# A change to a kernel

A Trainium2 kernel in Tile for eight cores. Each change is traced through the code before it is run; then its result is given, and at the end why.

## The inputs

From the reference program:

~~~python
kernel_name = 'mk_macaron_d1_jaxref_r2_db6366'
~~~

The reference program's inputs, by name, type and shape, before any split over the cores:

~~~text
L0_attn_x: bfloat16 [4, 2048, 512]
L0_attn_norm_w: bfloat16 [512]
L0_attn_W_in: bfloat16 [512, 2048]
L0_attn_conv_w: bfloat16 [1024, 1, 4]
L0_attn_conv_b: bfloat16 [1024]
L0_attn_W_x: bfloat16 [1024, 33]
L0_attn_w_dt: bfloat16 [1024]
L0_attn_b_dt: bfloat16 [1024]
L0_attn_A_log: bfloat16 [1024, 16]
L0_attn_D_param: bfloat16 [1024]
L0_attn_W_out: bfloat16 [1024, 512]
L0_ffn_weight: bfloat16 [512, 512]
L0_ffn_bias: bfloat16 [512]
~~~

## The kernel

This version passes the check below. Lines that stand in the diff are not repeated here, as marked.

~~~python
# ... lines 1 to 3 stand in the diff
    CoreAddress,
    get_dma_mask_from_physical,
    logical_to_physical_core_id,
)
F32 = mybir.dt.float32
BF = mybir.dt.bfloat16
# ... lines 10 to 25 stand in the diff
    return {
        "L0_attn_x": (pair, None, None),
        "L0_attn_conv_w": ("hbm", None, None),
        "L0_attn_conv_b": ("hbm",),
        "L0_attn_W_x": ("hbm", None),
        "L0_attn_w_dt": ("hbm",),
        "L0_attn_b_dt": ("hbm",),
        "L0_attn_A_log": ("hbm", None),
        "L0_attn_D_param": ("hbm",),
    }
def phys(arm, r):
    return logical_to_physical_core_id(arm.logical - arm.logical % 8 + r, arm.node_id_4)
def route(arm, r):
    tgt = phys(arm, r)
    ca = CoreAddress.from_physical(tgt)
    return dict(
        pid=ca.pnc,
        routing_id=ca.rid,
        dma_engine_mask=get_dma_mask_from_physical(int(arm) % 128, tgt),
    )
def n_engines(arm, src, dst):
    return bin(get_dma_mask_from_physical(phys(arm, src), phys(arm, dst))).count("1")
def kernel(tc, ins, outs):
    nc = tc.nc
    out = outs[0]
# ... lines 51 to 97 stand in the diff
        w_in = ins["L0_attn_W_in"]
        for part in range(2):
            SY.dma_start(
                out=win[:, :, part * 512:(part + 1) * 512],
# ... lines 102 to 425 stand in the diff
~~~

## The check

Each version is built for the chip and then run in the instruction-level simulator with its race detector on. The run must end, and the outputs must be finite and agree with the reference within bounds. A version can fail by a data race, a semaphore race, a deadlock, NaN or inf, wrong values, a read of memory that it has not written, or a refusal by the build. The simulator fills memory that was never written with NaN and refuses most reads of bytes that still belong to an earlier tile. Tile gives a tile its slot at its first write; tiles of one tag take their slots in the order in which the code first writes them, while other ready work may be reordered; a deadlock over slots is found when the kernel is built.

## Change 1, to the kernel above

~~~diff
--- before.py
+++ after.py
@@ -1,3 +1,4 @@
+import contextlib
 from concourse import mybir
 import concourse.bass as bass
 from concourse.libnrt import (
@@ -10,16 +11,17 @@
 AF = mybir.ActivationFunctionType
 ALU = mybir.AluOpType
 AX = mybir.AxisListType
+EngineType = mybir.EngineType
 POOL = mybir.EngineType.Pool
 SP = mybir.EngineType.SP
-T = 2048
 DM = 512
 NST = 16
-S = 256
-H = S // 2
-NCH = T // S
-NTB = S // 128
-NTT = H // 128
+SIZES = [256, 512, 512, 512, 256]
+START = [sum(SIZES[:i]) for i in range(len(SIZES))]
+NCH = len(SIZES)
+NA = 10
+DVE_EVERY = 10
+ROUND = 1048576.0
 G8 = [list(range(8))]
 def input_shard_spec():
     pair = ("core_a", "core_b")
@@ -51,47 +53,42 @@
     V, G, ACT, PE, SY = nc.vector, nc.gpsimd, nc.scalar, nc.tensor, nc.sync
     x_in = ins["L0_attn_x"]
     half = SY.partition_id() % 2
-    import contextlib
-    stack = contextlib.ExitStack()
-    with stack:
-        pool = lambda name, bufs, **k: stack.enter_context(
-            tc.tile_pool(name=name, bufs=bufs, **k)
-        )
+    with contextlib.ExitStack() as stack:
+        def pool(name, bufs, **k):
+            return stack.enter_context(tc.tile_pool(name=name, bufs=bufs, **k))
         cst = pool("cst", 1)
-        lnd = pool("lnd", 1)
         w1 = pool("w1", 1)
         w2 = pool("w2", 2)
         w3 = pool("w3", 3)
-        abuf = pool("abuf", 10)
-        psb = pool("psb", 3, space=bass.MemoryType.PSUM)
-        psy = pool("psy", 2, space=bass.MemoryType.PSUM)
-        psg = pool("psg", 3, space=bass.MemoryType.PSUM)
+        w6 = pool("w6", 6)
+        abuf = pool("abuf", NA)
+        cbuf = pool("cbuf", 14)
+        dbuf = pool("dbuf", 10)
+        psb = pool("psb", 2, space=bass.MemoryType.PSUM)
+        psy = pool("psy", 1, space=bass.MemoryType.PSUM)
+        psg = pool("psg", 2, space=bass.MemoryType.PSUM)
         dr = pool("dr", 1, space=bass.MemoryType.DRAM)
-        def gps(dt=F32):
-            return psg.tile([128, 512], F32, name="gps", tag="gps") if dt == F32 else psg.tile(
-                [128, 4, 128], BF, name="gpsb", tag="gps"
+        stack.enter_context(
+            tc.manual_schedule(
+                engines={EngineType.PE, EngineType.DVE, EngineType.Activation, EngineType.Pool, EngineType.SP}
             )
-        ident = cst.tile([128, 128], BF, name="ident")
-        G.memset(ident[:], 1.0)
-        G.affine_select(
-            out=ident[:], in_=ident[:], pattern=[[1, 128]], compare_op=ALU.is_equal,
-            fill=0.0, base=0, channel_multiplier=-1,
         )
-        ones = cst.tile([128, 128], BF, name="ones")
-        G.memset(ones[:], 1.0)
-        ones32 = cst.tile([128, 128], F32, name="ones32")
-        G.memset(ones32[:], 1.0)
-        mhalf = cst.tile([128, 1], F32, name="mhalf")
-        G.memset(mhalf[:], -0.5)
+        def gps():
+            return psg.tile([128, 512], F32, name="gps", tag="gps")
+        def gpsb():
+            return psg.tile([128, 4, 128], BF, name="gpsb", tag="gps")
+        def act_copy(o, i, **k):
+            ACT.activation(o, i, AF.Copy, **k)
+        x_tiles = {}
+        def load_x(c):
+            for i in range(SIZES[c] // 256):
+                xt = w2.tile([128, DM], BF, name="xt", tag=f"xt{i}")
+                off = half * (SIZES[c] // 2) + (START[c] + i * 128)
+                SY.dma_start(out=xt[:], in_=x_in[0, bass.ds(off, 128), :])
+                x_tiles[c, i] = xt
+        load_x(0)
         wtile = cst.tile([128, 4, DM], BF, name="wtile")
         SY.dma_start(out=wtile[:], in_=ins["L0_ffn_weight"][:, :].rearrange("(m p) k -> p m k", p=128))
-        x_tiles = {}
-        def load_x(c):
-            for i in range(NTT):
-                xt = w2.tile([128, DM], BF, name="xt", tag="xt")
-                SY.dma_start(out=xt[:], in_=x_in[0, bass.ds(half * H + (c * S + i * 128), 128), :])
-                x_tiles[c, i] = xt
-        load_x(0)
         fbias = cst.tile([1, DM], BF, name="fbias")
         SY.dma_start(out=fbias[:], in_=ins["L0_ffn_bias"][:].unsqueeze(0))
         win = cst.tile([128, 4, 1024], BF, name="win")
@@ -102,324 +99,486 @@
                 in_=w_in[:, bass.ds(half * 512 + part * 1024, 512)].rearrange("(k p) n -> p k n", p=128),
             )
         vecs = cst.tile([128, 4, 8], BF, name="vecs")
-        for i, nm in enumerate(["conv_b", "w_dt", "b_dt", "D_param", "norm_w"]):
+        for i, nm in enumerate(["norm_w", "conv_b", "w_dt", "b_dt", "D_param"]):
             SY.dma_start(
                 out=vecs[:, :, i:i + 1],
                 in_=ins["L0_attn_" + nm][:].rearrange("(b p o) -> p b o", p=128, o=1),
             )
         cw = cst.tile([128, 4, 4], BF, name="cw")
         SY.dma_start(out=cw[:], in_=ins["L0_attn_conv_w"][:, 0, :].rearrange("(b p) k -> p b k", p=128))
-        wxr = cst.tile([128, 4, 33], BF, name="wxr")
-        SY.dma_start(out=wxr[:], in_=ins["L0_attn_W_x"][:, :].rearrange("(b p) k -> p b k", p=128))
+        wx = cst.tile([128, 4, 33], BF, name="wx")
+        SY.dma_start(out=wx[:], in_=ins["L0_attn_W_x"][:, :].rearrange("(b p) k -> p b k", p=128))
         alog = cst.tile([128, 4, NST], BF, name="alog")
         SY.dma_start(out=alog[:], in_=ins["L0_attn_A_log"][:, :].rearrange("(b p) k -> p b k", p=128))
         wout = cst.tile([128, 8, DM], BF, name="wout")
         SY.dma_start(out=wout[:], in_=ins["L0_attn_W_out"][:, :].rearrange("(b p) k -> p b k", p=128))
-        V.tensor_scalar(fbias[:], fbias[:], 0.5, None, ALU.mult)
+        ident = cst.tile([128, 128], BF, name="ident")
+        G.memset(ident[:], 1.0)
+        G.affine_select(
+            out=ident[:], in_=ident[:], pattern=[[1, 128]], compare_op=ALU.is_equal,
+            fill=0.0, base=0, channel_multiplier=-1,
+        )
+        mhalf = cst.tile([128, 2], F32, name="mhalf")
+        G.memset(mhalf[:], -0.5)
+        ones = cst.tile([1, 128], BF, name="ones")
+        G.memset(ones[:], 1.0)
+        id32 = cst.tile([128, 128], F32, name="id32")
+        G.tensor_copy(id32[:], ident[:])
+        halo = cst.tile([128, 4, 3], BF, name="halo")
+        G.memset(halo[:], 0.0)
+        state = cst.tile([128, NST, 4], F32, name="state")
         vec32 = cst.tile([128, 4, 8], F32, name="vec32")
-        V.tensor_copy(vec32[:, :, 0:5], vecs[:, :, 0:5])
         cw32 = cst.tile([128, 4, 4], F32, name="cw32")
-        V.tensor_copy(cw32[:], cw[:])
+        aneg = cst.tile([128, 4, NST], F32, name="aneg")
+        cdiag = cst.tile([128, 4, 4, 128], BF, name="cdiag")
+        ddiag = cst.tile([128, 4, 128], BF, name="ddiag")
+        wdT = cst.tile([128, 4, DM], BF, name="wdT")
         def vec(i, b):
             return vec32[:, b, i:i + 1]
-        wxp = cst.tile([128, 4, 33], BF, name="wxp")
-        V.memset(wxp[:], 0.0)
-        V.tensor_copy(wxp[:, :, 0:16], wxr[:, :, 17:33])
-        V.tensor_copy(wxp[:, :, 32:33], wxr[:, :, 0:1])
-        aneg = cst.tile([128, 4, NST], F32, name="aneg")
-        ACT.activation(aneg[:], alog[:], AF.Exp)
-        V.tensor_scalar(aneg[:], aneg[:], -1.0, None, ALU.mult)
-        cdiag = cst.tile([128, 4, 4, 128], BF, name="cdiag")
-        ddiag = cst.tile([128, 4, 128], BF, name="ddiag")
-        for b in range(4):
-            for k in range(4):
-                V.tensor_scalar(cdiag[:, b, k, :], ident[:], cw32[:, b, k:k + 1], None, ALU.mult)
-            V.tensor_scalar(ddiag[:, b, :], ident[:], vec(3, b), None, ALU.mult)
-            V.tensor_scalar(win[:, b, :], win[:, b, :], vec(4, b), None, ALU.mult)
-        halo = cst.tile([128, 4, 3], BF, name="halo")
-        V.memset(halo[:], 0.0)
-        state = cst.tile([128, 4, NST], F32, name="state")
-        V.memset(state[:], 0.0)
-        xall = [lnd.tile([128, 2, 4, H], BF, name=f"xall{c}") for c in range(NCH)]
-        yall = [lnd.tile([128, 8, H], BF, name=f"yall{c}") for c in range(NCH)]
-        rland = [lnd.tile([33, S], F32, name=f"rland{c}") for c in range(NCH)]
-        bland = [lnd.tile([128, NTB, NST], F32, name=f"bland{c}") for c in range(NCH)]
-        oland = [dr.tile([8, H, DM], BF, name=f"oland{c}") for c in range(NCH)]
-        cdram = [dr.tile([NST, S], BF, name=f"cdram{c}") for c in range(NCH)]
+        XMAX = max(SIZES) // 2
+        xall = [cst.tile([128, 2, 4, XMAX], BF, name=f"xall{c}") for c in range(2)]
+        yall = [cst.tile([128, 8, SIZES[c] // 2], BF, name=f"yall{c}") for c in range(NCH)]
+        bland = [cst.tile([128, SIZES[c] // 128, 33], F32, name=f"bland{c}") for c in range(NCH)]
+        oland = [dr.tile([8, SIZES[c] // 2, DM], BF, name=f"oland{c}") for c in range(NCH)]
+        cdram = [dr.tile([NST, SIZES[c]], BF, name=f"cdram{c}") for c in range(NCH)]
         cc = stack.enter_context(
             tc.collective(
                 replica_groups=G8,
-                shared_outs=[t[:] for t in xall + yall + rland + bland + oland],
+                shared_outs=[t[:] for t in xall + yall + bland + oland],
                 sems=4 * NCH,
             )
         )
-        def rsqrt(dst, src, eps):
-            G.tensor_scalar(dst, src, eps, None, ALU.add)
-            G.tensor_tensor(dst, dst, mhalf[:], ALU.pow)
-        def stats(src):
-            st = w3.tile([128, 6], F32, name="st", tag="st")
-            V.bn_stats(st[:], src)
-            mv = w3.tile([128, 2], F32, name="mv", tag="mv")
-            V.bn_aggr(mv[:], st[:])
-            r = w3.tile([128, 2], F32, name="rs", tag="rs")
-            rsqrt(r[:, 0:1], mv[:, 1:2], 1e-5)
-            return mv, r
-        def quant(xm, r, eng):
-            x3 = xm.rearrange("p (b k) -> p b k", k=32)
-            sc = w2.tile([128, 3, 16], F32, name="qs", tag="qs")
-            am, s, inv = sc[:, 0, :], sc[:, 1, :], sc[:, 2, :]
-            V.tensor_reduce(am, x3, AX.X, ALU.max, apply_absolute_value=True)
-            if r is not None:
-                V.tensor_scalar(am, am, r, None, ALU.mult)
-            V.tensor_scalar(s, am, 1.0 / 7.5, 1e-30, ALU.mult, ALU.max)
-            V.reciprocal(inv, s)
-            if r is not None:
-                V.tensor_scalar(inv, inv, r, None, ALU.mult)
-            vv = w1.tile([128, 16, 32], F32, name="qv", tag="qv")
-            eng.tensor_tensor(vv[:], x3, inv.unsqueeze(2).to_broadcast([128, 16, 32]), ALU.mult)
-            mm = w1.tile([128, 16, 32], F32, name="qm", tag="qm")
-            ACT.activation(mm[:], vv[:], AF.Abs, scale=1048576.0)
-            eng.tensor_scalar(mm[:], mm[:], 1048576.0, None, ALU.max)
-            eng.tensor_tensor(vv[:], vv[:], mm[:], ALU.add)
-            q = w1.tile([128, 16, 32], BF, name="qq", tag="qq")
-            eng.tensor_tensor(q[:], vv[:], mm[:], ALU.subtract)
-            xd = w2.tile([128, 16, 32], BF, name="xd", tag="xd")
-            eng.tensor_tensor(xd[:], q[:], s.unsqueeze(2).to_broadcast([128, 16, 32]), ALU.mult)
-            return xd[:].rearrange("p b k -> p (b k)")
-        def transpose4(dst, src, evac):
-            p = gps(BF)
-            for k in range(4):
-                PE.transpose(p[:, k, :], src[:, k * 128:(k + 1) * 128], ident[:])
-            evac(dst, p[:])
-        def act_copy(o, i):
-            ACT.activation(o, i, AF.Copy)
-        wdT = cst.tile([128, 4, DM], BF, name="wdT")
-        for m in range(4):
-            xm = w2.tile([128, DM], F32, name="xm", tag="xm")
-            V.tensor_copy(xm[:], wtile[:, m, :])
-            wd = quant(xm[:], None, V)
-            transpose4(
-                wdT[:, :, m * 128:(m + 1) * 128], wd,
-                lambda o, i: ACT.activation(o, i, AF.Copy, scale=0.5),
-            )
-        def ffn(xd, res_bf):
-            xdT = w2.tile([128, 4, 128], BF, name="xdT", tag="xdT")
-            transpose4(xdT[:], xd, act_copy)
-            p = gps()
-            PE.matmul(p[:], ident[:], res_bf, start=True, stop=False)
-            PE.matmul(p[:], ones[0:1, :], fbias[:], start=False, stop=False)
-            for k in range(4):
-                PE.matmul(p[:], xdT[:, k, :], wdT[:, k, :], start=False, stop=(k == 3))
-            return p
-        def centred(src, mv):
-            nm = w3.tile([128, 1], F32, name="nm", tag="nm")
-            V.tensor_scalar(nm[:], mv[:, 0:1], -1.0, None, ALU.mult)
-            xm = w2.tile([128, DM], F32, name="xm", tag="xm")
-            ACT.activation(xm[:], src, AF.Identity, bias=nm[:])
-            return xm
         def send(arms_fn, engines=(POOL,)):
             for arm in tc.SwitchCoreId(list(engines), n=128):
                 arms_fn(arm, arm.logical % 8)
+        def quant_steps(xms, rs, res, vp):
+            n = len(xms)
+            sc = [w2.tile([128, 2, 16], F32, name="qs", tag=f"qs{i}") for i in range(n)]
+            x3 = [x[:].rearrange("p (b k) -> p b k", k=32) for x in xms]
+            for i in range(n):
+                V.tensor_reduce(sc[i][:, 0, :], x3[i], AX.X, ALU.max, apply_absolute_value=True)
+            for i in range(n):
+                V.tensor_scalar(
+                    sc[i][:, 0, :], sc[i][:, 0, :], 1.0 / 7.5 if rs is None else rs[i][1], 1e-30, ALU.mult, ALU.max
+                )
+            for i in range(n):
+                V.reciprocal(sc[i][:, 1, :], sc[i][:, 0, :])
+            if rs is not None:
+                for i in range(n):
+                    V.tensor_scalar(sc[i][:, 1, :], sc[i][:, 1, :], rs[i][0], None, ALU.mult)
+            yield 1
+            aa, qq = [], []
+            for i in range(n):
+                vp.tensor_tensor(x3[i], x3[i], sc[i][:, 1, :].unsqueeze(2).to_broadcast([128, 16, 32]), ALU.mult)
+            yield n
+            for i in range(n):
+                aa.append(w1.tile([128, DM], F32, name="aa", tag=f"aa{i}"))
+                ACT.activation(aa[i][:], xms[i][:], AF.Abs, scale=ROUND)
+            yield 1
+            for i in range(n):
+                V.scalar_tensor_tensor(xms[i][:], aa[i][:], ROUND, xms[i][:], ALU.max, ALU.add)
+            for i in range(n):
+                qq.append(w1.tile([128, DM], BF, name="qq", tag=f"qq{i}"))
+                V.scalar_tensor_tensor(qq[i][:], aa[i][:], ROUND, xms[i][:], ALU.max, ALU.subtract, reverse1=True)
+            yield 1
+            for i in range(n):
+                q3 = qq[i][:].rearrange("p (b k) -> p b k", k=32)
+                vp.tensor_tensor(q3, q3, sc[i][:, 0, :].unsqueeze(2).to_broadcast([128, 16, 32]), ALU.mult)
+                res.append(qq[i])
+            yield n
+        def transpose4(src):
+            p = gpsb()
+            for k in range(4):
+                PE.transpose(p[:, k, :], src[:, k * 128:(k + 1) * 128], ident[:])
+            return p
+        def ln_centre(srcs, xms, rs):
+            n = len(srcs)
+            mv = w2.tile([128, 2, 2], F32, name="mv", tag="mv")
+            for i in range(n):
+                st = w2.tile([128, 6], F32, name="st", tag="st")
+                V.bn_stats(st[:], srcs[i])
+                V.bn_aggr(mv[:, i, :], st[:])
+            nm = w2.tile([128, 2], F32, name="nm", tag="nm")
+            V.tensor_scalar(nm[:, 0:n], mv[:, 0:n, 0], -1.0, None, ALU.mult)
+            yield 0
+            r = w2.tile([128, 2, 2], F32, name="rr", tag="rr")
+            G.tensor_scalar(r[:, 0, 0:n], mv[:, 0:n, 1], 1e-5, 1.0, ALU.add, ALU.mult)
+            G.tensor_tensor(r[:, 0, 0:n], r[:, 0, 0:n], mhalf[:, 0:n], ALU.pow)
+            G.tensor_scalar(r[:, 1, 0:n], r[:, 0, 0:n], 1.0 / 7.5, 0.0, ALU.mult, ALU.add)
+            for i in range(n):
+                xm = w1.tile([128, DM], F32, name="xm", tag=f"xm{i}")
+                ACT.activation(xm[:], srcs[i], AF.Identity, bias=nm[:, i:i + 1])
+                xms.append(xm)
+                rs.append((r[:, 0, i:i + 1], r[:, 1, i:i + 1]))
+            yield 2
+        def ffn_steps(xds, residuals, consume):
+            n = len(xds)
+            for i in range(n):
+                p = transpose4(xds[i])
+                yield 1
+                xdT = w1.tile([128, 4, 128], BF, name="xdT", tag=f"xdT{i}")
+                act_copy(xdT[:], p[:])
+                yield 1
+                p = gps()
+                PE.matmul(p[:], ident[:], residuals[i], start=True, stop=False)
+                PE.matmul(p[:], ones[:], fbias[:], start=False, stop=False)
+                for k in range(4):
+                    PE.matmul(p[:], xdT[:, k, :], wdT[:, k, :], start=False, stop=(k == 3))
+                yield 1
+                consume(i, p)
+                yield 0
+        def drain(gen):
+            for _ in gen:
+                pass
         bases = {}
-        st8 = {}
-        def pro1(c, eng):
+        ch_of = {}
+        ctl = dict(block=False, ahead=lambda: 99)
+        def front(c, vp, need):
+            S = SIZES[c]
+            H = S // 2
+            NT, NTB = H // 128, S // 128
+            xts = [x_tiles.pop((c, i)) for i in range(NT)]
+            xms, rs, xds = [], [], []
+            yield from ln_centre([t[:] for t in xts], xms, rs)
+            yield from quant_steps(xms, rs, xds, vp)
+            if c == 0:
+                yield from weights()
+            x1s = []
+            def keep(i, p):
+                x1 = w1.tile([128, DM], BF, name="x1", tag=f"x1{i}")
+                act_copy(x1[:], p[:])
+                x1s.append(x1)
+            yield from ffn_steps(xds, [t[:] for t in xts], keep)
+            mv = w2.tile([128, 2, 2], F32, name="mv2", tag="mv2")
+            for i in range(NT):
+                st = w2.tile([128, 6], F32, name="st", tag="st")
+                V.bn_stats(st[:], x1s[i][:])
+                V.bn_aggr(mv[:, i, :], st[:])
+            yield 0
+            r = w2.tile([128, 2, 2], F32, name="r2", tag="r2")
+            f = w2.tile([128, 2, 4], F32, name="f2", tag="f2")
+            for i in range(NT):
+                G.tensor_scalar(r[:, i, 0:1], mv[:, i, 1:2], 1e-5, 1.0, ALU.add, ALU.mult)
+                G.tensor_scalar(r[:, i, 1:2], mv[:, i, 1:2], 1.0 + 1e-6, 1e-11, ALU.mult, ALU.add)
+                G.tensor_tensor(r[:, i, :], r[:, i, :], mhalf[:], ALU.pow)
+            yield 1
+            for i in range(NT):
+                V.tensor_scalar(f[:, i, 0:2], r[:, i, :], mv[:, i, 0:1], -1.0, ALU.mult, ALU.mult)
+                V.tensor_scalar(f[:, i, 2:3], r[:, i, 0:1], 1.0, None, ALU.add)
+            yield 0
+            xns = []
+            for i in range(NT):
+                xn = w1.tile([128, DM], BF, name="xn", tag=f"xn{i}")
+                ACT.activation(xn[:], x1s[i][:], AF.Identity, scale=r[:, i, 1:2], bias=f[:, i, 1:2])
+                xns.append(xn)
+            yield 1
+            xnT = w1.tile([128, 4, H], BF, name="xnT", tag="xnT")
+            for i in range(NT):
+                p = transpose4(xns[i][:])
+                base = w3.tile([128, DM], BF, name="base", tag=f"base{i}")
+                ACT.activation(base[:], x1s[i][:], AF.Identity, scale=f[:, i, 2:3], bias=f[:, i, 0:1])
+                bases[c, i] = base
+                act_copy(xnT[:, :, i * 128:(i + 1) * 128], p[:])
+                yield 1
             sem = cc.sems[4 * c]
-            xnT = w2.tile([128, 4, H], BF, name="xnT", tag="xnT")
-            for i in range(NTT):
-                xt = x_tiles.pop((c, i))
-                mv, r = stats(xt[:])
-                xm = centred(xt[:], mv)
-                xd = quant(xm[:], r[:, 0:1], eng)
-                p = ffn(xd, xt[:])
-                mv2, r2 = stats(p[:])
-                f = w3.tile([128, 5], F32, name="lnf", tag="lnf")
-                V.scalar_tensor_tensor(f[:, 0:1], r2[:, 0:1], mv2[:, 1:2], r2[:, 0:1], ALU.mult, ALU.mult)
-                rsqrt(f[:, 1:2], f[:, 0:1], 1e-6)
-                V.tensor_scalar(f[:, 2:3], f[:, 1:2], r2[:, 0:1], None, ALU.mult)
-                V.tensor_scalar(f[:, 3:4], mv2[:, 0:1], f[:, 2:3], -1.0, ALU.mult, ALU.mult)
-                V.tensor_scalar(f[:, 4:5], mv2[:, 0:1], r2[:, 0:1], -1.0, ALU.mult, ALU.mult)
-                V.tensor_scalar(r2[:, 1:2], r2[:, 0:1], 1.0, None, ALU.add)
-                xn = w2.tile([128, DM], BF, name="xn", tag="xn")
-                ACT.activation(xn[:], p[:], AF.Identity, scale=f[:, 2:3], bias=f[:, 3:4])
-                base = w3.tile([128, DM], BF, name="base", tag=f"base{i}")
-                ACT.activation(base[:], p[:], AF.Identity, scale=r2[:, 1:2], bias=f[:, 4:5])
-                bases[c, i] = base
-                transpose4(xnT[:, :, i * 128:(i + 1) * 128], xn[:], act_copy)
-            def go(arm, r):
-                for tgt in (r, r ^ 1):
-                    cc.remote_dma(xall[c][:, r % 2], xnT[:], remote_sem=sem, **route(arm, tgt))
+            land = xall[c % 2]
+            def go(arm, rk):
+                for tgt in (rk, rk ^ 1):
+                    for k in range(1 if H == XMAX else 4):
+                        if H == XMAX:
+                            d, s = land[:, rk % 2], xnT[:]
+                        else:
+                            d, s = land[:, rk % 2, k, 0:H], xnT[:, k, :]
+                        cc.remote_dma(d, s, remote_sem=sem, **route(arm, tgt))
             send(go)
-            cc.wait_inc(sem, 32, acquire=[xall[c][:]])
-            if c + 1 < NCH:
-                load_x(c + 1)
-        def pro2(c):
-            xp = w2.tile([128, 4, S + 3], BF, name="xp", tag="xp")
+            cc.wait_inc(sem, 32 * (1 if H == XMAX else 4), acquire=[land[:]])
+            yield 4
+            xp = w1.tile([128, 4, S + 3], BF, name="xp", tag="xp")
             G.tensor_copy(xp[:, :, 0:3], halo[:])
-            xc = w2.tile([128, 4, S], BF, name="xc", tag="xc")
+            xc = w1.tile([128, 4, S], BF, name="xc", tag="xc")
             sz = w2.tile([128, 4, S], BF, name="sz", tag="sz")
             def proj(col):
                 p = gps()
-                for hh in range(2):
-                    for k in range(4):
-                        PE.matmul(
-                            p[:, hh * H:(hh + 1) * H], win[:, k, col:col + 128], xall[c][:, hh, k, :],
-                            start=(k == 0 and hh == 0), stop=(k == 3), skip_group_check=True,
-                        )
+                for k in range(4):
+                    PE.matmul(p[:, 0:S], win[:, k, col:col + 128], land[:, :, k, 0:H], start=(k == 0), stop=(k == 3))
                 return p
             for b in range(4):
                 p = proj(b * 128)
+                yield 1
                 act_copy(xp[:, b, 3:3 + S], p[:, 0:S])
             G.tensor_copy(halo[:], xp[:, :, S:S + 3])
+            while ctl["ahead"]() < need:
+                yield 1
+            ctl["block"] = True
             for b in range(4):
                 p = gps()
                 for k in range(4):
                     PE.matmul(p[:, 0:S], cdiag[:, b, k, :], xp[:, b, k:k + S], start=(k == 0), stop=(k == 3))
-                ACT.activation(xc[:, b, :], p[:, 0:S], AF.Silu, bias=vec(0, b))
+                ACT.activation(xc[:, b, :], p[:, 0:S], AF.Silu, bias=vec(1, b))
+                yield 1
             for b in range(4):
                 p = proj(512 + b * 128)
                 ACT.activation(sz[:, b, :], p[:, 0:S], AF.Silu)
-            st8[c] = dict(xc=xc, sz=sz)
-        def pro3(c):
-            d = st8[c]
-            xc = d["xc"]
-            sem = cc.sems[4 * c + 1]
-            pr = gps()
-            for b in range(4):
-                PE.matmul(pr[0:33, 0:S], wxp[:, b, :], xc[:, b, :], start=(b == 0), stop=(b == 3))
-            prow = w2.tile([33, S], F32, name="prow", tag="prow")
-            act_copy(prow[:], pr[0:33, 0:S])
+                yield 1
+            ctl["block"] = False
             pt = gps()
             for tb in range(NTB):
                 for b in range(4):
                     PE.matmul(
-                        pt[:, tb * 16:(tb + 1) * 16], xc[:, b, tb * 128:(tb + 1) * 128], wxr[:, b, 1:17],
+                        pt[:, tb * 33:(tb + 1) * 33], xc[:, b, tb * 128:(tb + 1) * 128], wx[:, b, :],
                         start=(b == 0 and tb == 0), stop=(b == 3), skip_group_check=True,
                     )
-            pbt = w2.tile([128, NTB, NST], F32, name="pbt", tag="pbt")
-            act_copy(pbt[:].rearrange("p a b -> p (a b)"), pt[:, 0:NTB * 16])
-            def go(arm, r):
-                rt = route(arm, r ^ 1)
-                cc.remote_dma(rland[c][:], prow[:], remote_sem=sem, **rt)
-                cc.remote_dma(bland[c][:], pbt[:], remote_sem=sem, **rt)
-            send(go)
-            cc.wait_inc(sem, 32, acquire=[rland[c][:], bland[c][:]])
-            crow = w2.tile([NST, S], BF, name="crow", tag="crow")
-            V.tensor_tensor(crow[:], prow[0:NST, :], rland[c][0:NST, :], ALU.add)
+            yield 1
+            par = w1.tile([128, NTB, 33], F32, name="par", tag="par")
+            act_copy(par[:].rearrange("p a b -> p (a b)"), pt[:, 0:NTB * 33])
+            sem2 = cc.sems[4 * c + 1]
+            def go2(arm, rk):
+                cc.remote_dma(bland[c][:], par[:], remote_sem=sem2, **route(arm, rk ^ 1))
+            send(go2)
+            cc.wait_inc(sem2, 16, acquire=[bland[c][:]], block_collective=(c + 2 < NCH))
+            yield 4
+            bs = w2.tile([128, NTB, 33], F32, name="bs", tag="bs")
+            V.tensor_tensor(bs[:], par[:], bland[c][:], ALU.add)
+            cbf = w1.tile([128, NTB, NST], BF, name="cbf", tag="cbf")
+            V.tensor_copy(cbf[:], bs[:, :, 17:33])
+            yield 1
+            pc = gps()
+            for tb in range(NTB):
+                PE.matmul(pc[0:NST, tb * 128:(tb + 1) * 128], cbf[:, tb, :], ident[:], start=True, stop=True,
+                          skip_group_check=True)
+            pd = gps()
+            for tb in range(NTB):
+                PE.matmul(pd[:, tb * 128:(tb + 1) * 128], bs[:, tb, 0:1].to_broadcast([128, 128]), id32[:],
+                          start=True, stop=True, skip_group_check=True)
+            yield 1
+            crow = w1.tile([NST, S], BF, name="crow", tag="crow")
+            act_copy(crow[:], pc[0:NST, 0:S])
             SY.dma_start(out=cdram[c][:], in_=crow[:])
-            cb = w2.tile([128, NST, S], BF, name="cb", tag="cb")
-            SY.dma_start(
-                out=cb[:].rearrange("p n s -> p (n s)"),
-                in_=cdram[c][:].rearrange("n s -> (n s)").partition_broadcast(128),
-            )
-            bs = w2.tile([128, NTB, NST], F32, name="bs", tag="bs")
-            V.tensor_tensor(bs[:], pbt[:], bland[c][:], ALU.add)
-            dgs = []
+            d = dict(xc=xc, sz=sz, bs=bs, cb=[], dg=[])
+            ch_of[c] = d
+            for n in range(4):
+                feed(c, n)
+            while not ctl.get("exps_done", lambda: True)():
+                yield 1
+            while ctl["ahead"]() < 5 and c > 0:
+                break
+            dt = w1.tile([128, 4, S], F32, name="dt", tag="dt")
+            u = w1.tile([128, 4, S], BF, name="u", tag="u")
+            for b in range(4):
+                ACT.activation(dt[:, b, :], pd[:, 0:S], AF.Softplus, scale=vec(2, b), bias=vec(3, b))
+            d["dt"] = dt
+            d["ready"] = True
+            uT = w2.tile([128, NTB, 4, 128], BF, name="uT", tag="uT")
+            for b in range(4):
+                (V if b < 2 or c == 0 else G).tensor_tensor(u[:, b, :], dt[:, b, :], xc[:, b, :], ALU.mult)
+            yield 1
             for tb in range(NTB):
-                dg = w2.tile([128, NST, 128], BF, name="dg", tag=f"dg{tb}")
-                G.affine_select(
-                    out=dg[:], in_=bs[:, tb, :].unsqueeze(2).to_broadcast([128, NST, 128]),
-                    pattern=[[0, NST], [1, 128]], compare_op=ALU.is_equal, fill=0.0, base=0,
-                    channel_multiplier=-1,
-                )
-                dgs.append(dg)
-            pd = gps()
-            PE.matmul(pd[:, 0:S], ones32[32:33, :], prow[32:33, :], start=True, stop=False)
-            PE.matmul(pd[:, 0:S], ones32[32:33, :], rland[c][32:33, :], start=False, stop=True)
-            dt = w2.tile([128, 4, S], F32, name="dt", tag="dt")
-            u = w1.tile([128, 4, S], BF, name="u", tag="u")
-            for b in range(4):
-                ACT.activation(dt[:, b, :], pd[:, 0:S], AF.Softplus, scale=vec(1, b), bias=vec(2, b))
-            for b in range(4):
-                V.tensor_tensor(u[:, b, :], dt[:, b, :], xc[:, b, :], ALU.mult)
-            uT = w2.tile([128, NTB, 4, 128], BF, name="uT", tag="uT")
-            for tb in range(NTB):
-                p = gps(BF)
+                p = gpsb()
                 for b in range(4):
                     PE.transpose(p[:, b, :], u[:, b, tb * 128:(tb + 1) * 128], ident[:])
                 act_copy(uT[:, tb], p[:])
-            d.update(cb=cb, dgs=dgs, dt=dt, uT=uT)
-            d["y"] = w2.tile([128, 2, 4, H], BF, name="y", tag="y")
-        def scan(c, b):
-            d = st8[c]
-            py = psy.tile([128, S], F32, name="py", tag="py")
-            PE.matmul(py[:], ddiag[:, b, :], d["xc"][:, b, :], start=True, stop=False)
-            h = w2.tile([128, NST, S], BF, name="h", tag="h")
-            for g in range(4):
-                for n in range(4 * g, 4 * g + 4):
-                    a = abuf.tile([128, S], F32, name="a", tag="a")
-                    ACT.activation(a[:], d["dt"][:, b, :], AF.Exp, scale=aneg[:, b, n:n + 1])
-                    pb = psb.tile([128, S], F32, name="pb", tag="pb")
-                    for tb in range(NTB):
-                        PE.matmul(
-                            pb[:, tb * 128:(tb + 1) * 128], d["uT"][:, tb, b, :], d["dgs"][tb][:, n, :],
-                            start=(tb == 0), stop=True, skip_group_check=True,
-                        )
-                    V.tensor_tensor_scan(h[:, n, :], a[:], pb[:], state[:, b, n:n + 1], ALU.mult, ALU.add)
-                ch = w3.tile([128, 4, S], BF, name="ch", tag="ch")
-                G.tensor_tensor(ch[:], h[:, 4 * g:4 * g + 4, :], d["cb"][:, 4 * g:4 * g + 4, :], ALU.mult)
-                for i in range(4):
-                    PE.matmul(py[:], ident[:], ch[:, i, :], start=False, stop=(g == 3 and i == 3))
-            V.tensor_copy(state[:, b, :], h[:, :, S - 1])
-            for hh in range(2):
-                V.tensor_tensor(
-                    d["y"][:, hh, b, :], py[:, hh * H:(hh + 1) * H], d["sz"][:, b, hh * H:(hh + 1) * H], ALU.mult
-                )
-        def exch_y(c):
-            d = st8[c]
+            d["uT"] = uT
+            d["y"] = w1.tile([128, 2, 4, H], BF, name="y", tag="y")
+            yield 0
+        def feed(c, n):
+            S = SIZES[c]
+            NTB = S // 128
+            d = ch_of[c]
+            cb = cbuf.tile([128, S], BF, name="cb", tag="cb")
+            SY.dma_start(out=cb[:], in_=cdram[c][n, :].partition_broadcast(128))
+            d["cb"].append(cb)
+            dg = dbuf.tile([128, NTB, 128], BF, name="dg", tag="dg")
+            G.affine_select(
+                out=dg[:], in_=d["bs"][:, :, 1 + n:2 + n].to_broadcast([128, NTB, 128]),
+                pattern=[[0, NTB], [1, 128]], compare_op=ALU.is_equal, fill=0.0, base=0, channel_multiplier=-1,
+            )
+            d["dg"].append(dg)
+        def weights():
+            V.tensor_scalar(fbias[:], fbias[:], 0.5, None, ALU.mult)
+            for m0 in (0, 2):
+                xms, wds = [], []
+                for m in (m0, m0 + 1):
+                    xm = w1.tile([128, DM], F32, name="xm", tag=f"wm{m % 2}")
+                    act_copy(xm[:], wtile[:, m, :])
+                    xms.append(xm)
+                yield from quant_steps(xms, None, wds, V)
+                for m in (m0, m0 + 1):
+                    p = transpose4(wds[m % 2][:])
+                    act_copy(wdT[:, :, m * 128:(m + 1) * 128], p[:], scale=0.5)
+            V.tensor_copy(vec32[:, :, 0:5], vecs[:, :, 0:5])
+            V.tensor_copy(cw32[:], cw[:])
+            for b in range(4):
+                V.tensor_scalar(win[:, b, :], win[:, b, :], vec(0, b), None, ALU.mult)
+            ACT.activation(aneg[:], alog[:], AF.Exp)
+            G.tensor_scalar(aneg[:], aneg[:], -1.0, 0.0, ALU.mult, ALU.add)
+            for b in range(4):
+                for k in range(4):
+                    G.tensor_scalar(cdiag[:, b, k, :], ident[:], cw32[:, b, k:k + 1], 1.0, ALU.mult, ALU.mult)
+                G.tensor_scalar(ddiag[:, b, :], ident[:], vec(4, b), 1.0, ALU.mult, ALU.mult)
+        def back(c, vp):
+            S = SIZES[c]
+            H = S // 2
+            NT = H // 128
+            d = ch_of[c]
             sem = cc.sems[4 * c + 2]
-            def go(arm, r):
-                j = r % 2
-                for tgt in (r, r ^ 1):
-                    cc.remote_dma(
-                        yall[c][:, 4 * j:4 * j + 4], d["y"][:, tgt % 2], remote_sem=sem, **route(arm, tgt)
-                    )
+            def go(arm, rk):
+                j = rk % 2
+                for tgt in (rk, rk ^ 1):
+                    cc.remote_dma(yall[c][:, 4 * j:4 * j + 4], d["y"][:, tgt % 2], remote_sem=sem, **route(arm, tgt))
             send(go)
             cc.wait_inc(sem, 32, acquire=[yall[c][:]])
-        def epi(c, eng):
-            sem = cc.sems[4 * c + 3]
-            outs_t = []
-            for i in range(NTT):
+            yield 4
+            x2s, xms, rs, xds, ots = [], [], [], [], []
+            for i in range(NT):
                 p = gps()
                 PE.matmul(p[:], ident[:], bases.pop((c, i))[:], start=True, stop=False)
                 for k in range(8):
                     PE.matmul(p[:], yall[c][:, k, i * 128:(i + 1) * 128], wout[:, k, :], start=False, stop=(k == 7))
-                mv, r = stats(p[:])
-                xm = centred(p[:], mv)
-                x2 = w2.tile([128, DM], BF, name="x2", tag="x2")
+                yield 1
+                x2 = w1.tile([128, DM], BF, name="x2", tag=f"x2{i}")
                 act_copy(x2[:], p[:])
-                xd = quant(xm[:], r[:, 0:1], eng)
-                po = ffn(xd, x2[:])
-                ot = w2.tile([128, DM], BF, name="ot", tag=f"ot{i}")
-                act_copy(ot[:], po[:])
-                outs_t.append(ot)
-            def go(arm, r):
-                for i in range(NTT):
-                    cc.remote_dma(
-                        oland[c][r, i * 128:(i + 1) * 128, :], outs_t[i][:], remote_sem=sem, **route(arm, 0)
-                    )
-                if r == 0:
-                    cc.wait_inc(sem, NTT * sum(n_engines(arm, q, 0) for q in range(8)), acquire=[oland[c][:]])
+                x2s.append(x2)
+            yield 1
+            yield from ln_centre([x[:] for x in x2s], xms, rs)
+            yield from quant_steps(xms, rs, xds, vp)
+            def keep(i, p):
+                ot = w1.tile([128, DM], BF, name="ot", tag=f"ot{i}")
+                act_copy(ot[:], p[:])
+                ots.append(ot)
+            yield from ffn_steps(xds, [x[:] for x in x2s], keep)
+            yield 1
+            sem = cc.sems[4 * c + 3]
+            def go2(arm, rk):
+                for i in range(NT):
+                    cc.remote_dma(oland[c][rk, i * 128:(i + 1) * 128, :], ots[i][:], remote_sem=sem, **route(arm, 0))
+                if rk == 0:
+                    cc.wait_inc(sem, NT * sum(n_engines(arm, q, 0) for q in range(8)), acquire=[oland[c][:]])
                     SY.dma_start(
-                        out=out[:, c * S:(c + 1) * S, :].rearrange("b t f -> b (t f)"),
+                        out=out[:, START[c]:START[c] + S, :].rearrange("b t f -> b (t f)"),
                         in_=oland[c][:].rearrange("(b j) t f -> b (j t f)", j=2),
                     )
-            send(go, (POOL, SP))
-        pro1(0, V)
-        pro2(0)
-        pro3(0)
-        for c in range(NCH):
-            nxt = c + 1 < NCH
-            scan(c, 0)
-            if nxt:
-                pro1(c + 1, G)
-            scan(c, 1)
-            if c > 0:
-                epi(c - 1, G)
-            if nxt:
-                pro2(c + 1)
-            scan(c, 2)
-            if nxt:
-                pro3(c + 1)
-            scan(c, 3)
-            exch_y(c)
-        epi(NCH - 1, V)
+            send(go2, (POOL, SP))
+            yield 0
+        units = [(c, n, b) for c in range(NCH) for n in range(NST) for b in range(4)]
+        NU = len(units)
+        a_of, pb_of, ch_t, h4 = {}, {}, {}, {}
+        py = {}
+        pos = dict(a=0, bx=0, ys=0)
+        def emit_exp(k):
+            c, n, b = units[k]
+            S = SIZES[c]
+            a = abuf.tile([128, S], F32, name="a", tag="a")
+            ACT.activation(a[:], ch_of[c]["dt"][:, b, :], AF.Exp, scale=aneg[:, b, n:n + 1])
+            a_of[k] = a
+        def emit_bx(k):
+            c, n, b = units[k]
+            S = SIZES[c]
+            pb = psb.tile([128, 512], F32, name="pb", tag="pb")
+            for tb in range(S // 128):
+                PE.matmul(
+                    pb[:, tb * 128:(tb + 1) * 128], ch_of[c]["uT"][:, tb, b, :], ch_of[c]["dg"][n][:, tb, :],
+                    start=(tb == 0), stop=True, skip_group_check=True,
+                )
+            pb_of[k] = pb
+        def emit_scan(k):
+            c, n, b = units[k]
+            S = SIZES[c]
+            if b == 0:
+                h4[c, n] = w3.tile([128, 4, S], BF, name="h4", tag="h4")
+            h = h4[c, n]
+            init = 0.0 if c == 0 else state[:, n, b:b + 1]
+            V.tensor_tensor_scan(h[:, b, :], a_of.pop(k)[:], pb_of.pop(k)[:, 0:S], init, ALU.mult, ALU.add)
+            if b == 3 and c + 1 < NCH:
+                V.tensor_copy(state[:, n, :], h[:, :, S - 1])
+        def emit_cmul(k):
+            c, n, b = units[k]
+            S = SIZES[c]
+            ch = w6.tile([128, S], BF, name="ch", tag="ch")
+            eng = V if k % DVE_EVERY == 0 else G
+            eng.tensor_tensor(ch[:], h4[c, n][:, b, :], ch_of[c]["cb"][n][:], ALU.mult)
+            ch_t[k] = ch
+        def emit_ysum(k):
+            c, n, b = units[k]
+            S = SIZES[c]
+            if n == 0:
+                py[c, b] = psy.tile([128, 512], F32, name="py", tag=f"py{b}")
+                PE.matmul(py[c, b][:, 0:S], ddiag[:, b, :], ch_of[c]["xc"][:, b, :], start=True, stop=False)
+            PE.matmul(py[c, b][:, 0:S], ident[:], ch_t.pop(k)[:], start=False, stop=(n == NST - 1))
+        def emit_gate(c, b):
+            S = SIZES[c]
+            H = S // 2
+            d = ch_of[c]
+            V.tensor_tensor(
+                d["y"][:, :, b, :], py.pop((c, b))[:, 0:S].rearrange("p (h t) -> p h t", h=2),
+                d["sz"][:, b, :].rearrange("p (h t) -> p h t", h=2), ALU.mult,
+            )
+        class Task:
+            def __init__(self, gen):
+                self.gen, self.wait, self.done = gen, 0, False
+            def step(self):
+                while not self.done:
+                    if self.wait > 0:
+                        self.wait -= 1
+                        return
+                    try:
+                        self.wait = next(self.gen)
+                    except StopIteration:
+                        self.done = True
+        drain(front(0, V, 0))
+        if NCH > 1:
+            load_x(1)
+        LAG = 4
+        tasks = []
+        fronts = {}
+        k_now = [0]
+        ctl["ahead"] = lambda: pos["a"] - k_now[0]
+        cur_need = [0]
+        ctl["exps_done"] = lambda: pos["a"] >= cur_need[0]
+        for k in range(NU + LAG + 3):
+            k_now[0] = k
+            kk = k % 64
+            c = k // 64
+            if kk == 0 and c < NCH:
+                cur_need[0] = 64 * (c + 1)
+                if c + 1 < NCH:
+                    fronts[c + 1] = Task(front(c + 1, G, NA - 2))
+            if k < NU:
+                if kk == 0 and c > 0:
+                    while not fronts[c].done:
+                        fronts[c].step()
+                lim = 0
+                while pos["a"] < min(NU, k + NA - 1) and lim < (2 if pos["a"] > k else 9):
+                    if ctl["block"] and pos["a"] > k:
+                        break
+                    if "dt" not in ch_of.get(units[pos["a"]][0], {}):
+                        break
+                    emit_exp(pos["a"])
+                    pos["a"] += 1
+                    lim += 1
+                while pos["bx"] < min(NU, k + 2):
+                    if "uT" not in ch_of.get(units[pos["bx"]][0], {}):
+                        break
+                    emit_bx(pos["bx"])
+                    pos["bx"] += 1
+                emit_scan(k)
+                if units[k][2] == 0 and units[k][1] + 4 < NST:
+                    feed(c, units[k][1] + 4)
+            if 0 <= k - 1 < NU:
+                emit_cmul(k - 1)
+            if 0 <= k - LAG < NU:
+                emit_ysum(k - LAG)
+            if 0 <= k - LAG - 1 < NU:
+                cg, ng, bg = units[k - LAG - 1]
+                if ng == NST - 1:
+                    emit_gate(cg, bg)
+                    if bg == 3:
+                        tasks.append(Task(back(cg, G if cg + 1 < NCH else V)))
+            if c + 1 in fronts:
+                fronts[c + 1].step()
+                if kk == 40 and c + 2 < NCH:
+                    load_x(c + 2)
+            for t in tasks:
+                t.step()
+        for t in tasks:
+            while not t.done:
+                t.step()
~~~

### Trace

1. The diff in order.
 - Header: `SIZES = [256, 512, 512, 512, 256]`, `START`, `NCH` = 5, `NA` = 10.
 - Pools: w1 (1 buffer), w2, w3, w6, abuf 10, cbuf 14, dbuf 10; PSUM psb 2, psy 1, psg 2. `tc.manual_schedule` now names PE, DVE, Activation, Pool and SP.
 - Constants: `vecs` reordered, `wx` unpermuted, `id32` added; `xall` falls to two buffers; `rland` is dropped and `bland` widened to 33 columns.
 - `quant_steps`, `ln_centre` and `ffn_steps` become generators using w1 tags such as `aa{i}`, `qq{i}`, `xm{i}`, `xdT{i}`.
 - `front`, `feed`, `weights` and `back` replace pro1 to epi. Weight preparation moves inside `front(0)`.
 - Scan units `(c, n, b)`: emit_exp, bx, scan, cmul, ysum and gate, with a driver loop.

2. PSUM. psb has one tag with 2 buffers, psy has tags py0 to py3 with 1 each, and psg has one tag with 2. That is 2 + 4 + 2 = 8 banks, exactly the number that exist. `[128, 512]` F32 is 2 KiB, one bank. This fits.

3. SBUF bytes per partition.
 - cst: about 59,656, of which yall is 16,384, xall 8,192, win and wout 8,192 each.
 - w1: about 52,904, including dt 8,192, xp 4,120, and xc, u and y at 4,096 each.
 - w2: about 22,400. w3: 18,432. w6: 6,144.
 - abuf 20,480, cbuf 14,336, dbuf 10,240.
 - The sum is about 204,600 against about 208 KiB. Padding small tiles adds under 1 KiB. Space closes.

4. Vector indices. The list order is norm_w 0, conv_b 1, w_dt 2, b_dt 3, D 4. Uses: `vec(0, b)` scales win, `vec(1, b)` is the Silu bias, `scale=vec(2, b), bias=vec(3, b)` feed Softplus, and `vec(4, b)` scales ddiag. All match.

5. Projection columns. The old code took C from 17:33, dt from 0 and B from 1:17. The new code uses `bs[:, :, 17:33]`, `bs[:, tb, 0:1]` and `1 + n:2 + n`. `pd` computes sum over k of bs[k]·id32[k, t] = bs[t] on every row. `pt` starts only at `b == 0 and tb == 0`; later blocks write disjoint columns whose bits are clear and so overwrite, the idiom the Trainium skill allows on its PSUM page. Values agree.

6. Is `xall[c % 2]` overwritten by the peer while still read? Chunk 2 lands where chunk 0 lay. A peer sends chunk 2 after its `cc.wait_inc(sem2, 16, ..., block_collective=(c + 2 < NCH))` for chunk 0. That increment comes from the `par` transfer, and `par` is copied from `pt`, whose matmuls follow all eight `proj` calls on PE. The Trainium skill's TensorE page has matmuls complete in program order, so the reads of `land` are over. Closed.

7. Semaphore counts. With H = 256, self and peer give 16 each, 32. With H = 128, four transfers from each of two senders give 8 × 16 = 128 = `32 * 4`. sem2 receives one transfer, 16. y gives 32. Each chunk has its own four semaphores. Counts agree.

8. Now the one-buffer tags in the first trip, `drain(front(0, V, 0))`. For c = 0, S = 256, H = 128, NT = 1. `x_tiles` yields one tile and `xms` has one entry, tag `xm0`. `quant_steps(xms, rs, xds, vp)` runs with n = 1: `qq.append(w1.tile([128, DM], BF, name="qq", tag=f"qq{i}"))` takes the only slot of tag `qq0`. Call this tile Q1. It ends in `res.append(qq[i])`, so xds = [Q1].

9. Next is `if c == 0: yield from weights()`. Inside, m0 = 0 uses `wm0` and `wm1`, distinct from `xm0`, and calls `quant_steps(xms, None, wds, V)` with n = 2. Tags are `aa0`, `aa1`, `qq0`, `qq1`. Is `aa0` free? Its last readers are the two `scalar_tensor_tensor` calls of the first quant, earlier on DVE, so yes. Is `qq0` free? The new tile Q2 has tag `qq0` in `w1 = pool("w1", 1)`, so its first write needs Q1 released.

10. Who still reads Q1? After `weights()` finishes, `yield from ffn_steps(xds, [t[:] for t in xts], keep)` calls `transpose4(xds[i])`, which issues `PE.transpose(p[:, k, :], src[:, k * 128:(k + 1) * 128], ident[:])` on Q1. A release depends on all accessors of a tile, so Q1 is held until these four transposes are done.

11. Can those transposes run before Q2 is written? They need only Q1, ident and a psg slot, so free reordering could hoist them. However `tc.manual_schedule(engines={EngineType.PE, EngineType.DVE, ...})` places PE under the code's order, taking the call by its name. In that order PE first meets, from `weights`, `p = transpose4(wds[m % 2][:])` for m = 0, 1, 2, 3, and only then the transposes of Q1.

12. The cycle: the DVE write of Q2 waits for the release of Q1; the release waits for the PE transposes of Q1; these stand behind the PE transposes of `wds[0]`, which is Q2; and those wait for the DVE write of Q2. It occurs on chunk 0, on every core, with no dependence on timing. More psg slots do not matter, since PE never gets that far.

13. Do the other one-buffer tags have this shape?
 - `xm0` in front: its last read is in its own quant.
 - The second pass of weights (m0 = 2) writes `qq0` after the transposes of m = 0, which precede it in code; it closes by itself.
 - `dt` is rewritten only after `ctl["exps_done"]`, so the old Exp reads come first.
 - `xc` has its last reads at n = 0 of the scan, before the next conv.
 - `y` is first rewritten at the next `emit_gate`, after the send in `back`.
 - xds of later fronts and of `back` pass straight from quant into `ffn_steps`. A `back` and a `front` interleaved by `step` share `qq0` too, so similar holding is possible there, but it lies after step 12.

14. Weighing. Space, banks, counts, indices and the reused landing buffers hold on the printed lines. The sharing of `qq0` between the live `xds[0]` and `weights()` closes a slot cycle as soon as PE keeps code order, and the build looks for such cycles. The remaining doubt is whether the manual schedule really holds PE to that order. The forecast is a deadlock over the `qq0` slot, found at build time.

Verdict before the run: it deadlocks (chance of passing: 10 in 100).

### Result

The version deadlocked.

~~~text
concourse.bass_interp.DeadlockException: Deadlock detected!
Tile qq_244 (needed by I-245, InstTensorScalarPtr from kernel.py::182) is waiting for a slot of tag 'qq0' of pool 'w1' (bufs=1); all of that tag's slots are held by qq_220.
If the tiles on a line above must be live at the same time, raise bufs= for their tag or give some of them another tag.
Core 0, ins I-247, InstTensorScalarPtr from kernel.py::182 deadlocked waiting for instruction I-245, InstTensorScalarPtr from kernel.py::182 to start in instruction I-247
Core 0, ins I-248, InstTensorTensor from kernel.py::186 deadlocked waiting for instruction I-245, InstTensorScalarPtr from kernel.py::182 to complete in instruction I-248
Core 0, ins I-248, InstTensorTensor from kernel.py::186 deadlocked waiting for instruction I-247, InstTensorScalarPtr from kernel.py::182 to start in instruction I-248
Core 0, ins I-249, InstTensorTensor from kernel.py::186 deadlocked waiting for instruction I-248, InstTensorTensor from kernel.py::186 to start in instruction I-249
Core 0, ins I-251, InstMatmult from kernel.py::192 deadlocked waiting for instruction I-245, InstTensorScalarPtr from kernel.py::182 to complete in instruction I-251
Core 0, ins I-251, InstMatmult from kernel.py::192 deadlocked waiting for instruction I-248, InstTensorTensor from kernel.py::186 to complete in instruction I-251
Core 0, ins I-252, InstMatmult from kernel.py::192 deadlocked waiting for instruction I-245, InstTensorScalarPtr from kernel.py::182 to complete in instruction I-252
Core 0, ins I-252, InstMatmult from kernel.py::192 deadlocked waiting for instruction I-248, InstTensorTensor from kernel.py::186 to complete in instruction I-252
Core 0, ins I-252, InstMatmult from kernel.py:
~~~

## Trying a fix

Steps 8 to 12 found it: qq_220 is Q1 in `xds`, qq_244 is Q2 from `weights()`, and I-245 is its first DVE write; I-251 and I-252 are PE transposes behind it. Moving `weights()` ahead of Q1's creation ends the overlap without another buffer.

~~~diff
--- before.py
+++ after.py
@@ -238,10 +238,10 @@
             H = S // 2
             NT, NTB = H // 128, S // 128
+            if c == 0:
+                yield from weights()
             xts = [x_tiles.pop((c, i)) for i in range(NT)]
             xms, rs, xds = [], [], []
             yield from ln_centre([t[:] for t in xts], xms, rs)
             yield from quant_steps(xms, rs, xds, vp)
-            if c == 0:
-                yield from weights()
             x1s = []
             def keep(i, p):
~~~

The transposes of `wds` now precede the write of Q1, and Q1 goes straight into `ffn_steps`; `wdT` and `fbias` are still ready before use. Space is unchanged. In a chunk of two tiles, `front` last reads `qq1` at loop step 12, while `back` writes its `qq` tiles from step 15 on, so that sharing should close. The main risk is a race or a wrong value in later chunks that the build failure hid. Chance of passing: 80 in 100.

The patched version passed the check.

The run confirms that the slot cycle on `qq0` is gone and that no fault of later chunks stood behind it; the patched version was not run on a chip. The patch cures the fault and adds no buffer. It gives up the change's placing of `weights()` after chunk 0's first centring and quantisation: these now stand behind the weight preparation in the code.

## Why change 1 failed

A slot frees only after all accessors of its tile, and tiles of one tag are first written in code order. All the transposes here, those of `weights()` and those of `ffn_steps`, write PSUM tiles of the one tag `gps`. That order alone puts the reader of Q1 behind the weight transposes, whatever the manual schedule does with PE.

Before the change the weight loop stood ahead of the first `pro1`, and each `quant` result went straight into its transposes, so no second tile of the tag came between a result and its last reader.

On a chip. The build stops while the instructions are being ordered, so no program exists and nothing reaches a chip.

The trace in hindsight. The forecast before the run, a deadlock at build time, was right, by the right cause. Steps 8 to 12 decided it.

One sentence of step 11 is false: free reordering could not hoist the transposes of Q1, because their output tile shares the tag `gps` with the weight transposes that the code writes first. The step also rested on a guess, taking `tc.manual_schedule` "by its name"; the message does not show it for PE and the cycle does not need it.

Step 13 left open the sharing of `qq0` by an interleaved `back` and `front`. The patched version keeps those lines and passed, so no deadlock arises there.

To carry over. When a helper is called again between its first result and that result's last reader, and the tag from which it allocates has no buffer to spare, under an order fixed by the code, such as that of the first writes of one tag, check whether the second first write waits for a reader placed behind work that needs it.
